# Transformer block: self-attention, cross-attention and gated feed-forward, with layer norms

A Trainium2 kernel in raw Bass, and a series of changes to it. Each change is traced through the code, then its result is given.

The kernel runs three passes over the batches: self-attention `sa`, cross-attention `ca` and the feed-forward pass `ff`, with `x_sa` and `x_ca` in DRAM between them. `over_batches` peels each pass into `FILL`, `START`, a `Fori` loop of `STEADY` iterations, `LAST` and `DRAIN`, so that one iteration works on the previous, current and next batch. In the attention passes small products called units alternate between the two banks of `unit_ps`; PE computes a unit, ACT copies its high part out (for an `o` unit partitions 64 to 127, for a `wo` unit nothing), DVE finishes it and raises `unit_done`, and PE waits for the unit two places earlier before it reuses a bank. Matrix products use a high and a low float32r part of each operand, while scores, transposed probabilities and head outputs pass through `s_ps`, `pt_ps` and `o_sum`. Explicit counting semaphores order the engines, and SP issues the loads and stores.

## The inputs

The reference program's inputs, by name, type and shape:

~~~text
x: float32 [32, 256, 256]
ctx_768: float32 [32, 256, 192]
L0_xattn_ln1_g: float32 [256]
L0_xattn_ln1_b: float32 [256]
L0_xattn_ln2_g: float32 [256]
L0_xattn_ln2_b: float32 [256]
L0_xattn_ln3_g: float32 [256]
L0_xattn_ln3_b: float32 [256]
L0_xattn_sa_wq: float32 [256, 1024]
L0_xattn_sa_wk: float32 [256, 1024]
L0_xattn_sa_wv: float32 [256, 1024]
L0_xattn_sa_wo: float32 [1024, 256]
L0_xattn_sa_bo: float32 [256]
L0_xattn_ca_wq: float32 [256, 1024]
L0_xattn_ca_wk: float32 [192, 1024]
L0_xattn_ca_wv: float32 [192, 1024]
L0_xattn_ca_wo: float32 [1024, 256]
L0_xattn_ca_bo: float32 [256]
L0_xattn_ff_w1: float32 [256, 2048]
L0_xattn_ff_b1: float32 [2048]
L0_xattn_ff_w2: float32 [1024, 256]
L0_xattn_ff_b2: float32 [256]
~~~

## The kernel

This version passes the check below.

~~~python
from contextlib import ExitStack
import concourse.bass as bass
from concourse import mybir
F32 = mybir.dt.float32
F32R = mybir.dt.float32r
ALU = mybir.AluOpType
ACT = mybir.ActivationFunctionType
AX_X = mybir.AxisListType.X
P = 128
D = 256
DK = D // P
S = 256
IT = S // P
H = 16
DH = 64
DA = H * DH
PAIRS = H // 2
HALF = PAIRS // 2
LEAD = 2
RING = 4
T_LAG, O_LAG, A_LAG = 2, 3, 4
X_STEP = PAIRS - LEAD - 1
STAGES = 4
EPS = 1e-5
SCALE = DH ** -0.5
DFF = 4 * D
FT = DFF // P
WCOLS = 2048
FILL, START, STEADY, LAST, DRAIN = ("nxt",), ("cur", "nxt"), ("prv", "cur", "nxt"), ("prv", "cur"), ("prv",)
LEFT, RIGHT = slice(0, DH), slice(DH, 2 * DH)
class Units:
    def __init__(self, x_units, batches):
        self.order = [unit for m in range(PAIRS) for units in units_of(m, x_units) for unit in units]
        self.batches = batches
        self.before_loop = self._size(FILL) + self._size(START)
        self.total = self.before_loop + (batches - 2) * len(self.order) + self._size(LAST) + self._size(DRAIN)
        assert len(self.order) % 2 == 0
    def _size(self, parts):
        return sum(part in parts for _, part in self.order)
    def _ahead(self, t, parts):
        if parts in (FILL, START):
            return self._size(FILL) if parts == START else 0
        if parts == DRAIN:
            return self.total - self._size(DRAIN)
        return self.before_loop
    def _place(self, unit, parts):
        return [u for u, part in self.order if part in parts].index(unit)
    def through(self, t, unit, parts):
        n = self._ahead(t, parts) + self._place(unit, parts) + 1
        return (t - 1) * len(self.order) + n if parts in (STEADY, LAST) else n
    def ahead(self, t, parts):
        n = self._ahead(t, parts)
        return (t - 1) * len(self.order) + n if parts in (STEADY, LAST) else n
    def through_qk(self, t, m, parts):
        if m >= LEAD:
            return self.through(t, ("qk", m), parts)
        before = [u for u, part in self.order if part in (FILL if parts == START else STEADY)]
        return self.ahead(t, parts) - (len(before) - before.index(("qk", m)) - 1)
    def bank(self, unit, parts):
        return (self._ahead(None, parts) + self._place(unit, parts)) % 2
def units_of(m, x_units):
    other = [(("v", 0, 1), "cur"), (("wo", 0, 0), "prv"), (("wo", 0, 1), "prv"), (("v", 1, 0), "cur"),
             (("v", 1, 1), "cur"), (("wo", 1, 0), "prv"), (("wo", 1, 1), "prv"), (("v", 0, 0), "nxt")][m]
    qk = (("qk", m + LEAD), "cur") if m < PAIRS - LEAD else (("qk", m + LEAD - PAIRS), "nxt")
    o = (("o", m - O_LAG), "cur") if m >= O_LAG else (("o", m - O_LAG + PAIRS), "prv")
    x = [(("x", i), "nxt") for i in range(x_units if m == X_STEP else 0)]
    return [other, qk] + x[:1], [o] + x[1:]
def pair_behind(t, m, lag, parts):
    if m >= lag:
        return (t, m - lag) if "cur" in parts else None
    return (t - 1, m - lag + PAIRS) if "prv" in parts else None
def batch_of(t, part):
    return t - 1 if part == "prv" else t if part == "cur" else t + 1
def at_least(eng, sem, value):
    if not (isinstance(value, int) and value <= 0):
        eng.wait_ge(sem, value)
def over_batches(eng, batches, iteration, unroll=1):
    iteration(-1, FILL, 1)
    iteration(0, START, 0)
    with eng.Fori(1, batches - unroll, unroll) as t:
        for i in range(unroll):
            iteration(t + i if i else t, STEADY, (1 + i) % 2)
    iteration(batches - 1, LAST, 1)
    iteration(batches, DRAIN, 0)
def block_kernel(nc, x, ctx, ln1_g, ln1_b, ln2_g, ln2_b, ln3_g, ln3_b, sa_wq, sa_wk, sa_wv, sa_wo, sa_bo,
                 ca_wq, ca_wk, ca_wv, ca_wo, ca_bo, ff_w1, ff_b1, ff_w2, ff_b2, out):
    B = x.shape[0]
    DC = ctx.shape[2]
    stack = ExitStack()
    with stack:
        def sb(name, shape, dt=F32):
            return stack.enter_context(nc.sbuf_tensor(name, shape, dt))
        def psum(name, shape):
            return stack.enter_context(nc.psum_tensor(name, shape, F32))
        def sem(name):
            return stack.enter_context(nc.semaphore(name))
        x_sa = nc.dram_tensor("x_sa_dram", (B, S, D), F32).ap()
        x_ca = nc.dram_tensor("x_ca_dram", (B, S, D), F32).ap()
        s_ps = psum("s_ps", [P, 2, 2, IT * S])
        pt_ps = psum("pt_ps", [P, 2, 2 * S])
        unit_ps = psum("unit_ps", [P, 2, 2 * S])
        w_hi = sb("w_hi", [P, 4, WCOLS], F32R)
        w_lo = sb("w_lo", [P, 4, WCOLS], F32R)
        w_stage = sb("w_stage", [P, STAGES, WCOLS])
        ln_gain = sb("ln_gain", [P, 3, D])
        ln_bias = sb("ln_bias", [P, 3, D])
        b1_col = sb("b1_col", [P, 2 * FT])
        out_bias = sb("out_bias", [P, 3, D])
        ident = sb("ident", [P, P])
        neg_half = sb("neg_half", [P, IT])
        eps = sb("eps", [P, IT])
        x_ln = sb("x_ln", [P, IT, D])
        x_n = sb("x_n", [P, IT, D])
        ctx_in = sb("ctx_in", [P, IT, DK * P])
        x_res = sb("x_res", [P, IT, D])
        x_rb = sb("x_rb", [P, IT, D])
        x_out = sb("x_out", [P, IT, D])
        bn = sb("bn", [P, IT, 6])
        mean_var = sb("mean_var", [P, IT, 2])
        var_eps = sb("var_eps", [P, IT])
        rstd = sb("rstd", [P, IT])
        hT_hi = sb("hT_hi", [P, 2, DK, S], F32R)
        hT_lo = sb("hT_lo", [P, 2, DK, S], F32R)
        qk_hi = sb("qk_hi", [P, RING, 2, S], F32R)
        qk_lo = sb("qk_lo", [P, RING, 2, S], F32R)
        v_hl = sb("v_hl", [P, IT, H, 2 * DH], F32R)
        probs = sb("probs", [P, 2, 2 * IT, S])
        neg_max = sb("neg_max", [P, 2, 2 * IT])
        row_sum = sb("row_sum", [P, 2, 2 * IT])
        row_inv = sb("row_inv", [P, 2, 2 * IT])
        pT_hi = sb("pT_hi", [P, 2, 2, 2 * S], F32R)
        pT_lo = sb("pT_lo", [P, 2, 2, 2 * S], F32R)
        o_lo = sb("o_lo", [DH, 2, 2 * S])
        o_sum = sb("o_sum", [P, 2, S])
        hid = o_sum
        a_hi = sb("a_hi", [P, PAIRS, S], F32R)
        a_lo = sb("a_lo", [P, PAIRS, S], F32R)
        gate = sb("gate", [P, 2, S])
        const_ready = sem("const_ready")
        ident_zero = sem("ident_zero")
        param_ld = sem("param_ld")
        stage_ld = [sem(f"stage_ld{i}") for i in range(STAGES)]
        w_hi_done = sem("w_hi_done")
        w_done = sem("w_done")
        class NormSemaphores:
            def __init__(self, name):
                self.x_ld = sem(f"{name}_x_ld")
                self.res_ld = sem(f"{name}_res_ld")
                self.stored = sem(f"{name}_stored")
                self.bn_done = sem(f"{name}_bn_done")
                self.stats_done = sem(f"{name}_stats_done")
                self.scaled = sem(f"{name}_scaled")
                self.eps_done = sem(f"{name}_eps_done")
                self.rstd_ready = sem(f"{name}_rstd_ready")
                self.ln_done = sem(f"{name}_ln_done")
                self.x_full = sem(f"{name}_x_full")
                self.x_hi = sem(f"{name}_x_hi")
                self.xrb_done = sem(f"{name}_xrb_done")
        class AttentionPass(NormSemaphores):
            def __init__(self, name, norm, x_in, x_to, has_ctx, weights, w0, before):
                super().__init__(name)
                self.norm, self.x_in, self.x_to, self.weights, self.w0, self.before = norm, x_in, x_to, weights, w0, before
                self.has_ctx = has_ctx
                self.kv = 1 if has_ctx else 0
                self.x_parts = [(0, range(DK)), (1, range(DK))] if has_ctx else [(0, range(k, k + 1)) for k in range(DK)]
                self.units = Units(len(self.x_parts), B)
                self.ctx_ld = sem(f"{name}_ctx_ld")
                self.qk_full = sem(f"{name}_qk_full")
                self.qk_hi = sem(f"{name}_qk_hi")
                self.v_full = sem(f"{name}_v_full")
                self.v_hi = sem(f"{name}_v_hi")
                self.s_full = sem(f"{name}_s_full")
                self.max_done = sem(f"{name}_max_done")
                self.exp_done = sem(f"{name}_exp_done")
                self.inv_done = sem(f"{name}_inv_done")
                self.norm_done = sem(f"{name}_norm_done")
                self.pt_full = sem(f"{name}_pt_full")
                self.pt_hi = sem(f"{name}_pt_hi")
                self.pt_lo = sem(f"{name}_pt_lo")
                self.o_full = sem(f"{name}_o_full")
                self.o_bot = sem(f"{name}_o_bot")
                self.a_hi_done = sem(f"{name}_a_hi_done")
                self.a_done = sem(f"{name}_a_done")
                self.wo_full = sem(f"{name}_wo_full")
                self.unit_done = sem(f"{name}_unit_done")
        class FeedForwardPass(NormSemaphores):
            def __init__(self, name, norm, x_in):
                super().__init__(name)
                self.norm, self.x_in, self.has_ctx = norm, x_in, False
                self.x_lo = sem(f"{name}_x_lo")
                self.p_full = sem(f"{name}_p_full")
                self.gate_done = sem(f"{name}_gate_done")
                self.hid_done = sem(f"{name}_hid_done")
                self.u_hi = sem(f"{name}_u_hi")
                self.u_lo = sem(f"{name}_u_lo")
                self.w2_full = sem(f"{name}_w2_full")
                self.y_done = sem(f"{name}_y_done")
        sa = AttentionPass("sa", 0, x, x_sa, False, [(sa_wq, SCALE), (sa_wk, 1.0), (sa_wv, 1.0), (sa_wo, 1.0)], 0, None)
        ca = AttentionPass("ca", 1, x_sa, x_ca, True, [(ca_wq, SCALE), (ca_wk, 1.0), (ca_wv, 1.0), (ca_wo, 1.0)], 4, sa)
        ff = FeedForwardPass("ff", 2, x_ca)
        passes = (sa, ca)
        after = {sa: ca, ca: ff}
        w1_v = ff_w1.rearrange("(k p) n -> p k n", p=P)
        staged = [(w, scale, slot) for ph in passes for slot, (w, scale) in enumerate(ph.weights)]
        staged += [(w1_v[:, 0, :], 1.0, 0), (w1_v[:, 1, :], 1.0, 1), (ff_w2, 1.0, 2)]
        assert DC - P == P // 2
        def w_pieces(n):
            w = staged[n][0]
            if w.shape[0] == P:
                return [(w, slice(0, P), slice(0, WCOLS))]
            if w.shape[0] == DC:
                return [(w[0:P, :], slice(0, P), slice(0, DA)), (w[P:, :], LEFT, slice(DA, 2 * DA)), (w[P:, :], RIGHT, slice(DA, 2 * DA))]
            return [(w.rearrange("(k p) n -> p k n", p=P), slice(0, P), slice(0, WCOLS))]
        def weights_after(ph):
            return range(ph.w0 + 4, min(ph.w0 + 8, len(staged)))
        def tiles(a):
            return a.rearrange("(i p) d -> p i d", p=P)
        def f32(a):
            return a.bitcast(F32)
        block = stack.enter_context(nc.Block())
        @block.sync
        def _(sp):
            def load_weight(n):
                if n >= STAGES:
                    sp.wait_ge(w_done, n - STAGES + 1)
                for w, rows, cols in w_pieces(n):
                    dst = w_stage[rows, n % STAGES, cols]
                    if len(w.shape) == 3:
                        dst = dst.rearrange("p (k n) -> p k n", k=w.shape[1])
                    sp.dma_start(dst, w).then_inc(stage_ld[n % STAGES], 16)
            def load_inputs(ph, b):
                at_least(sp, ph.ln_done, b)
                sp.dma_start(x_ln[:], tiles(ph.x_in[b])).then_inc(ph.x_ld, 16)
                if ph.has_ctx:
                    at_least(sp, ph.x_full, len(ph.x_parts) * b)
                    sp.dma_start(ctx_in[:, :, 0:DC], tiles(ctx[b])).then_inc(ph.ctx_ld, 16)
                    sp.dma_start(ctx_in[:, :, DC:], tiles(ctx[b])[:, :, P:]).then_inc(ph.ctx_ld, 16)
            def attention(ph):
                def iteration(t, parts, _parity):
                    if "nxt" in parts and not (ph.before and parts == FILL):
                        load_inputs(ph, t + 1)
                    if parts == FILL and not ph.before:
                        for n in range(4):
                            load_weight(n)
                    if parts == START:
                        for n in weights_after(ph):
                            load_weight(n)
                    if parts == DRAIN:
                        sp.wait_ge(ph.ln_done, B)
                        load_inputs(after[ph], 0)
                    if "prv" in parts:
                        sp.wait_ge(ph.unit_done, ph.units.through(t, ("wo", 1, 1), parts))
                        sp.dma_start(tiles(ph.x_to[t - 1]), x_out[:]).then_inc(ph.stored, 16)
                        sp.wait_ge(ph.stored, 16 * t)
                    if "cur" in parts:
                        at_least(sp, ph.xrb_done, t)
                        sp.dma_start(x_res[:], tiles(ph.x_in[t])).then_inc(ph.res_ld, 16)
                over_batches(sp, B, iteration)
            for i, (g, b) in enumerate(((ln1_g, ln1_b), (ln2_g, ln2_b), (ln3_g, ln3_b))):
                sp.dma_start(ln_gain[:, i, :], g.unsqueeze(0).broadcast_to([P, D])).then_inc(param_ld, 16)
                sp.dma_start(ln_bias[:, i, :], b.unsqueeze(0).broadcast_to([P, D])).then_inc(param_ld, 16)
            sp.dma_start(b1_col[:], ff_b1.rearrange("(k p) -> p k", p=P),
                             allow_slow_non_contiguous=True).then_inc(param_ld, 16)
            for i, b in enumerate((sa_bo, ca_bo, ff_b2)):
                sp.dma_start(out_bias[:, i, :], b.unsqueeze(0).broadcast_to([P, D])).then_inc(param_ld, 16)
            for ph in passes:
                attention(ph)
            def iteration(t, parts, _parity):
                if "nxt" in parts and parts != FILL:
                    load_inputs(ff, t + 1)
                if "prv" in parts:
                    sp.wait_ge(ff.y_done, IT * t)
                    sp.dma_start(tiles(out[t - 1]), x_out[:]).then_inc(ff.stored, 16)
                    sp.wait_ge(ff.stored, 16 * t)
                if "cur" in parts:
                    at_least(sp, ff.xrb_done, t)
                    sp.dma_start(x_res[:], tiles(x_ca[t])).then_inc(ff.res_ld, 16)
            over_batches(sp, B, iteration, unroll=2)
            sp.wait_ge(ff.stored, 16 * B)
        @block.tensor
        def _(pe):
            def three(a_hi, a_lo, b_hi, b_lo):
                return [(a_hi, b_hi), (a_hi, b_lo), (a_lo, b_hi)]
            def product(dst, terms, start=True, stop=True):
                for n, (a, b) in enumerate(terms):
                    last = nc.tensor.matmul(dst, a, b, start=start and n == 0, stop=stop and n == len(terms) - 1)
                return last
            def attention(ph):
                def scores(t, m, parts):
                    g = t * PAIRS + m
                    r = m % RING
                    pe.wait_ge(ph.unit_done, ph.units.through_qk(t, m, parts))
                    at_least(pe, ph.exp_done, g - 1)
                    for it in range(IT):
                        rows = slice(it * P, (it + 1) * P)
                        for n, (q, k) in enumerate(((qk_hi, qk_hi), (qk_hi, qk_lo), (qk_lo, qk_hi))):
                            for hd, part in enumerate((LEFT, RIGHT)):
                                last = nc.tensor.matmul(s_ps[:, m % 2, hd, it * S:(it + 1) * S], q[part, r, 0, rows],
                                                        k[part, r, 1, :], start=n == 0, stop=n == 2)
                    last.then_inc(ph.s_full, 1)
                def transpose_probs(t, m):
                    g = t * PAIRS + m
                    pe.wait_ge(ph.norm_done, g + 1)
                    at_least(pe, ph.pt_lo, g)
                    for hd in range(2):
                        for jt in range(IT):
                            for it in range(IT):
                                last = nc.tensor.transpose(pt_ps[:, hd, jt * S + it * P:jt * S + (it + 1) * P],
                                                           probs[:, m % 2, hd * IT + it, jt * P:(jt + 1) * P], ident[:])
                    last.then_inc(ph.pt_full, 1)
                def projection(slot, cols, side, tokens):
                    terms = []
                    for k in range(DK):
                        w = slice(k * DA + cols.start, k * DA + cols.stop)
                        if side == 1 and k == DK - 1:
                            terms += [(w_hi[:, slot, w], hT_hi[:, side, k, tokens]), (w_lo[LEFT, slot, w], hT_hi[LEFT, side, k, tokens])]
                        else:
                            terms += three(w_hi[:, slot, w], w_lo[:, slot, w], hT_hi[:, side, k, tokens], hT_lo[:, side, k, tokens])
                    return terms
                def run_unit(t, parts, unit, part):
                    b = batch_of(t, part)
                    if unit[0] in ("qk", "v") and part == "nxt":
                        pe.wait_ge(ph.unit_done, ph.units.through(t, ("x", len(ph.x_parts) - 1), parts))
                    bank = unit_ps[:, ph.units.bank(unit, parts), :]
                    at_least(pe, ph.unit_done, ph.units.through(t, unit, parts) - 2)
                    if unit[0] == "qk":
                        m = unit[1]
                        if parts == FILL and m == 0:
                            pe.wait_ge(w_done, ph.w0 + 2)
                        cols = slice(m * P, (m + 1) * P)
                        product(bank[:, 0:S], projection(0, cols, 0, slice(0, S)))
                        product(bank[:, S:2 * S], projection(1, cols, ph.kv, slice(0, S))).then_inc(ph.qk_full, 1)
                    elif unit[0] == "wo":
                        _, half, it = unit
                        pe.wait_ge(ph.a_done, b * PAIRS + (half + 1) * HALF)
                        rows = slice(it * P, (it + 1) * P)
                        product(bank[:, 0:D],
                                [term for m in range(half * HALF, (half + 1) * HALF)
                                 for term in three(a_hi[:, m, rows], a_lo[:, m, rows], w_hi[:, 3, m * D:(m + 1) * D],
                                                   w_lo[:, 3, m * D:(m + 1) * D])]).then_inc(ph.wo_full, 1)
                    elif unit[0] == "o":
                        m = unit[1]
                        pe.wait_ge(ph.pt_lo, b * PAIRS + m + 1)
                        for hd in range(2):
                            for n, (jt, pT) in enumerate((jt, pT) for jt in range(IT) for pT in (pT_hi, pT_lo)):
                                last = nc.tensor.matmul(bank[:, hd * S:(hd + 1) * S], v_hl[:, jt, 2 * m + hd, :],
                                                        pT[:, m % 2, hd, jt * S:(jt + 1) * S], start=n == 0, stop=n == 3)
                        last.then_inc(ph.o_full, 1)
                    elif unit[0] == "v":
                        _, c, jt = unit
                        if parts == FILL and jt == 0:
                            pe.wait_ge(w_done, ph.w0 + 3)
                        rows = slice(jt * P, (jt + 1) * P)
                        cols = slice(c * HALF * P, (c + 1) * HALF * P)
                        product(bank, [(h, w) for w, h in projection(2, cols, ph.kv, rows)]).then_inc(ph.v_full, 1)
                    else:
                        i = unit[1]
                        side, chunks = ph.x_parts[i]
                        if side == 1:
                            pe.wait_ge(ph.ctx_ld, 32 * (b + 1))
                        elif i == 0:
                            pe.wait_ge(ph.ln_done, b + 1)
                        src = (x_n, ctx_in)[side]
                        for n, k in enumerate(chunks):
                            for it in range(IT):
                                last = nc.tensor.transpose(bank[:, n * S + it * P:n * S + (it + 1) * P],
                                                           src[:, it, k * P:(k + 1) * P], ident[:])
                        last.then_inc(ph.x_full, 1)
                def iteration(t, parts, _parity):
                    if parts == FILL and ph.before:
                        pe.wait_ge(ph.before.unit_done, ph.before.units.total)
                    if parts == START:
                        pe.wait_ge(w_done, ph.w0 + 4)
                    for m in range(PAIRS):
                        before, behind = units_of(m, len(ph.x_parts))
                        if "cur" in parts:
                            scores(t, m, parts)
                        for unit in before:
                            if unit[1] in parts:
                                run_unit(t, parts, *unit)
                        if pair := pair_behind(t, m, T_LAG, parts):
                            transpose_probs(*pair)
                        for unit in behind:
                            if unit[1] in parts:
                                run_unit(t, parts, *unit)
                over_batches(pe, B, iteration)
            pe.wait_ge(const_ready, 3)
            for ph in passes:
                attention(ph)
            def hidden(t, m, parity):
                g = t * FT + m
                if m == 0:
                    pe.wait_ge(ff.x_lo, t + 1)
                at_least(pe, ff.hid_done, g - 3)
                for half in range(2):
                    cols = slice(half * DFF + m * P, half * DFF + (m + 1) * P)
                    last = product(s_ps[:, m % 4 // 2, m % 2, half * S:(half + 1) * S],
                                   [term for k in range(DK) for term in three(w_hi[:, k, cols], w_lo[:, k, cols],
                                                                              hT_hi[:, parity, k, :], hT_lo[:, parity, k, :])])
                last.then_inc(ff.p_full, 1)
            def down(b, m):
                pe.wait_ge(ff.u_lo, b * FT + m + 1)
                if m == 0:
                    at_least(pe, ff.y_done, IT * b)
                for it, bank in enumerate((unit_ps[:, 0, :], unit_ps[:, 1, :])):
                    rows = slice(it * P, (it + 1) * P)
                    last = product(bank[:, 0:D], three(a_hi[:, m, rows], a_lo[:, m, rows],
                                                       w_hi[:, 2, m * D:(m + 1) * D], w_lo[:, 2, m * D:(m + 1) * D]),
                                   start=m == 0, stop=m == FT - 1)
                    if m == FT - 1:
                        last.then_inc(ff.w2_full, 1)
            def iteration(t, parts, parity):
                if parts == START:
                    pe.wait_ge(w_done, len(staged))
                for m in range(FT):
                    if "cur" in parts:
                        hidden(t, m, parity)
                    if m == FT - 2 and "nxt" in parts:
                        pe.wait_ge(ff.ln_done, t + 2)
                        for k in range(DK):
                            for it in range(IT):
                                last = nc.tensor.transpose(pt_ps[:, 0, k * S + it * P:k * S + (it + 1) * P],
                                                           x_n[:, it, k * P:(k + 1) * P], ident[:])
                        last.then_inc(ff.x_full, 1)
                    if m < 2 and "prv" in parts:
                        down(t - 1, m + FT - 2)
                    if m >= 2 and "cur" in parts:
                        down(t, m - 2)
            over_batches(pe, B, iteration, unroll=2)
        @block.scalar
        def _(act):
            def split_weight(n):
                act.wait_ge(stage_ld[n % STAGES], 16 * sum(len(w_pieces(k)) for k in range(n % STAGES, n + 1, STAGES)))
                _, scale, slot = staged[n]
                nc.scalar.activation(w_hi[:, slot, :], w_stage[:, n % STAGES, :], ACT.Copy, scale=scale).then_inc(w_hi_done, 1)
            def attention(ph):
                def split_probs(t, m):
                    act.wait_ge(ph.pt_full, t * PAIRS + m + 1)
                    nc.scalar.copy(pT_hi[:, m % 2, :, :], pt_ps[:]).then_inc(ph.pt_hi, 1)
                def split_heads(t, m, parts):
                    done = ph.units.ahead(t, parts) if m == PAIRS - A_LAG else ph.units.through(t, ("o", m), parts)
                    act.wait_ge(ph.unit_done, done)
                    nc.scalar.copy(a_hi[:, m, :], o_sum[:, m % 2, :]).then_inc(ph.a_hi_done, 1)
                def exponentials(t, m):
                    act.wait_ge(ph.max_done, t * PAIRS + m + 1)
                    for r in range(2 * IT):
                        op = nc.scalar.activation(probs[:, m % 2, r, :], s_ps[:, m % 2, r // IT, r % IT * S:(r % IT + 1) * S],
                                                  ACT.Exp, bias=neg_max[:, m % 2, r:r + 1],
                                                  accum_out=row_sum[:, m % 2, r:r + 1])
                    op.then_inc(ph.exp_done, 1)
                def split_unit(t, parts, unit, part):
                    b = batch_of(t, part)
                    bank = unit_ps[:, ph.units.bank(unit, parts), :]
                    if unit[0] == "qk":
                        act.wait_ge(ph.qk_full, b * PAIRS + unit[1] + 1)
                        nc.scalar.copy(qk_hi[:, unit[1] % RING, :, :], bank.rearrange("p (a s) -> p a s", a=2)).then_inc(ph.qk_hi, 1)
                    elif unit[0] == "o":
                        act.wait_ge(ph.o_full, b * PAIRS + unit[1] + 1)
                        nc.scalar.copy(o_lo[:, unit[1] % 2, :], bank[DH:P, :]).then_inc(ph.o_bot, 1)
                    elif unit[0] == "v":
                        _, c, jt = unit
                        act.wait_ge(ph.v_full, 4 * b + 2 * c + jt + 1)
                        nc.scalar.copy(v_hl[:, jt, c * PAIRS:(c + 1) * PAIRS, LEFT],
                                       bank.rearrange("p (h d) -> p h d", d=DH)).then_inc(ph.v_hi, 1)
                    elif unit[0] == "x":
                        i = unit[1]
                        side, chunks = ph.x_parts[i]
                        act.wait_ge(ph.x_full, len(ph.x_parts) * b + i + 1)
                        nc.scalar.copy(hT_hi[:, side, chunks.start:chunks.stop, :],
                                       bank[:, 0:len(chunks) * S].rearrange("p (k s) -> p k s", s=S)).then_inc(ph.x_hi, 1)
                def iteration(t, parts, _parity):
                    if parts == FILL and not ph.before:
                        for n in range(4):
                            split_weight(n)
                    for m in range(PAIRS):
                        before, behind = units_of(m, len(ph.x_parts))
                        if pair := pair_behind(t, m, 1, parts):
                            exponentials(*pair)
                        if pair := pair_behind(t, m, A_LAG, parts):
                            split_heads(t, pair[1], parts)
                        for unit in before:
                            if unit[1] in parts:
                                split_unit(t, parts, *unit)
                        if pair := pair_behind(t, m, T_LAG, parts):
                            split_probs(*pair)
                        for unit in behind:
                            if unit[1] in parts:
                                split_unit(t, parts, *unit)
                        if parts == DRAIN and m < 3:
                            if m == 0:
                                act.wait_ge(ph.unit_done, ph.units.through(B - 1, ("qk", PAIRS - 1), LAST))
                            split_weight(weights_after(ph)[m])
                        if parts == DRAIN and m == PAIRS - 1 and len(weights_after(ph)) > 3:
                            act.wait_ge(ph.unit_done, ph.units.total)
                            split_weight(weights_after(ph)[3])
                over_batches(act, B, iteration)
            act.wait_ge(param_ld, 16 * 10)
            for ph in passes:
                attention(ph)
            def gelu(t, m):
                g = t * FT + m
                act.wait_ge(ff.p_full, g + 1)
                at_least(act, ff.hid_done, g - 1)
                nc.scalar.activation(gate[:, m % 2, :], s_ps[:, m % 4 // 2, m % 2, S:2 * S], ACT.Gelu,
                                     bias=b1_col[:, FT + m:FT + m + 1]).then_inc(ff.gate_done, 1)
            def hidden_hi(t, m):
                act.wait_ge(ff.hid_done, t * FT + m + 1)
                nc.scalar.copy(a_hi[:, m, :], hid[:, m % 2, :]).then_inc(ff.u_hi, 1)
            def iteration(t, parts, parity):
                for m in range(FT):
                    if "cur" in parts:
                        gelu(t, m)
                        if m:
                            hidden_hi(t, m - 1)
                        if m == FT - 1:
                            hidden_hi(t, m)
                    if m == FT - 2 and "nxt" in parts:
                        act.wait_ge(ff.x_full, t + 2)
                        nc.scalar.copy(hT_hi[:, 1 - parity, :, :], pt_ps[:, 0, :].rearrange("p (k s) -> p k s", s=S)).then_inc(ff.x_hi, 1)
            over_batches(act, B, iteration, unroll=2)
        @block.vector
        def _(dve):
            def split_weight(n):
                dve.wait_ge(w_hi_done, n + 1)
                _, scale, slot = staged[n]
                nc.vector.scalar_tensor_tensor(w_lo[:, slot, :], w_stage[:, n % STAGES, :], scale, f32(w_hi[:, slot, :]),
                                               ALU.mult, ALU.subtract).then_inc(w_done, 1)
            def norm_statistics(ph, b):
                dve.wait_ge(ph.x_ld, 16 * (b + 1))
                for it in range(IT):
                    op = nc.vector.bn_stats(bn[:, it, :], x_ln[:, it, :])
                op.then_inc(ph.bn_done, 1)
            def norm_moments(ph, b):
                for it in range(IT):
                    op = nc.vector.bn_aggr(mean_var[:, it, :], bn[:, it, :])
                op.then_inc(ph.stats_done, 1)
                dve.wait_ge(ph.stats_done, b + 1)
                for it in range(IT):
                    op = nc.vector.scalar_tensor_tensor(x_n[:, it, :], x_ln[:, it, :], mean_var[:, it, 0:1], ln_gain[:, ph.norm, :],
                                                        ALU.subtract, ALU.mult)
                op.then_inc(ph.scaled, 1)
            def normalise(ph, b):
                dve.wait_ge(ph.scaled, b + 1)
                dve.wait_ge(ph.rstd_ready, b + 1)
                for it in range(IT):
                    op = nc.vector.scalar_tensor_tensor(x_n[:, it, :], x_n[:, it, :], rstd[:, it:it + 1], ln_bias[:, ph.norm, :],
                                                        ALU.mult, ALU.add)
                op.then_inc(ph.ln_done, 1)
            def attention(ph):
                def maxima(t, m):
                    dve.wait_ge(ph.s_full, t * PAIRS + m + 1)
                    nc.vector.tensor_reduce(neg_max[:, m % 2, :], s_ps[:, m % 2, :, :].rearrange("p h (i j) -> p (h i) j", j=S),
                                            AX_X, ALU.max, negate=True).then_inc(ph.max_done, 1)
                def invert_sums(t, m):
                    dve.wait_ge(ph.exp_done, t * PAIRS + m + 1)
                    nc.vector.reciprocal(row_inv[:, m % 2, :], row_sum[:, m % 2, :]).then_inc(ph.inv_done, 1)
                def split_probs(t, m):
                    dve.wait_ge(ph.pt_hi, t * PAIRS + m + 1)
                    nc.vector.tensor_tensor(pT_lo[:, m % 2, :, :], pt_ps[:], f32(pT_hi[:, m % 2, :, :]),
                                            ALU.subtract).then_inc(ph.pt_lo, 1)
                def finish_unit(t, parts, unit, part):
                    b = batch_of(t, part)
                    bank = unit_ps[:, ph.units.bank(unit, parts), :]
                    if unit[0] == "qk":
                        r = unit[1] % RING
                        dve.wait_ge(ph.qk_hi, b * PAIRS + unit[1] + 1)
                        op = nc.vector.tensor_tensor(qk_lo[:, r, :, :], bank.rearrange("p (a s) -> p a s", a=2),
                                                     f32(qk_hi[:, r, :, :]), ALU.subtract)
                    elif unit[0] == "o":
                        g = b * PAIRS + unit[1]
                        dve.wait_ge(ph.o_bot, g + 1)
                        at_least(dve, ph.a_done, g - 1)
                        for hd, part in enumerate((LEFT, RIGHT)):
                            cols = slice(hd * S, (hd + 1) * S)
                            op = nc.vector.tensor_tensor(o_sum[part, unit[1] % 2, :], bank[LEFT, cols], o_lo[:, unit[1] % 2, cols], ALU.add)
                    elif unit[0] == "v":
                        _, c, jt = unit
                        dve.wait_ge(ph.v_hi, 4 * b + 2 * c + jt + 1)
                        heads = slice(c * PAIRS, (c + 1) * PAIRS)
                        op = nc.vector.tensor_tensor(v_hl[:, jt, heads, RIGHT], bank.rearrange("p (h d) -> p h d", d=DH),
                                                     f32(v_hl[:, jt, heads, LEFT]), ALU.subtract)
                    elif unit[0] == "x":
                        i = unit[1]
                        side, chunks = ph.x_parts[i]
                        dve.wait_ge(ph.x_hi, len(ph.x_parts) * b + i + 1)
                        for n, k in enumerate(chunks):
                            half = side == 1 and k == DK - 1
                            rows = RIGHT if half else slice(0, P)
                            dst = hT_hi if half else hT_lo
                            op = nc.vector.tensor_tensor(dst[rows, side, k, :], bank[rows, n * S:(n + 1) * S],
                                                         f32(hT_hi[rows, side, k, :]), ALU.subtract)
                    else:
                        _, half, it = unit
                        dve.wait_ge(ph.wo_full, 4 * b + 2 * half + it + 1)
                        if half == 0:
                            dve.wait_ge(ph.xrb_done, b + 1)
                            op = nc.vector.tensor_tensor(x_out[:, it, :], bank[:, 0:D], x_rb[:, it, :], ALU.add)
                        else:
                            dve.wait_ge(ph.unit_done, ph.units.through(t, ("wo", 0, it), parts))
                            op = nc.vector.tensor_tensor(x_out[:, it, :], bank[:, 0:D], x_out[:, it, :], ALU.add)
                    op.then_inc(ph.unit_done, 1)
                def iteration(t, parts, _parity):
                    prepared = parts == FILL and ph.before
                    for m in range(PAIRS):
                        before, behind = units_of(m, len(ph.x_parts))
                        if m == 2 and "nxt" in parts and not prepared:
                            dve.wait_ge(ph.bn_done, t + 2)
                        if "cur" in parts:
                            maxima(t, m)
                        if m == 2 and "nxt" in parts and not prepared:
                            norm_moments(ph, t + 1)
                        if pair := pair_behind(t, m, 1, parts):
                            invert_sums(*pair)
                        for unit in before:
                            if unit[1] in parts:
                                finish_unit(t, parts, *unit)
                        if m == 1 and "nxt" in parts and not prepared:
                            norm_statistics(ph, t + 1)
                        if m == 3 and "nxt" in parts and not prepared:
                            normalise(ph, t + 1)
                            if parts == FILL:
                                for n in range(4):
                                    split_weight(n)
                        if pair := pair_behind(t, m, T_LAG, parts):
                            split_probs(*pair)
                        for unit in behind:
                            if unit[1] in parts:
                                finish_unit(t, parts, *unit)
                        if parts == DRAIN and m < 3:
                            split_weight(weights_after(ph)[m])
                        if parts == DRAIN and m == 3:
                            norm_statistics(after[ph], 0)
                            dve.wait_ge(after[ph].bn_done, 1)
                            norm_moments(after[ph], 0)
                        if parts == DRAIN and m == HALF:
                            normalise(after[ph], 0)
                        if parts == DRAIN and m == PAIRS - 1 and len(weights_after(ph)) > 3:
                            split_weight(weights_after(ph)[3])
                over_batches(dve, B, iteration)
            dve.wait_ge(param_ld, 16 * 10)
            for ph in passes:
                attention(ph)
            def gated(t, m):
                g = t * FT + m
                dve.wait_ge(ff.gate_done, g + 1)
                at_least(dve, ff.u_lo, g - 1)
                nc.vector.scalar_tensor_tensor(hid[:, m % 2, :], s_ps[:, m % 4 // 2, m % 2, 0:S], b1_col[:, m:m + 1],
                                               gate[:, m % 2, :], ALU.add, ALU.mult).then_inc(ff.hid_done, 1)
            def iteration(t, parts, parity):
                for m in range(FT):
                    nxt = "nxt" in parts and parts != FILL
                    if m == 3 and nxt:
                        dve.wait_ge(ff.bn_done, t + 2)
                    if "cur" in parts:
                        gated(t, m)
                    if m == 3 and nxt:
                        norm_moments(ff, t + 1)
                    if m == 1 and "prv" in parts:
                        dve.wait_ge(ff.xrb_done, t)
                        for it, bank in enumerate((unit_ps[:, 0, :], unit_ps[:, 1, :])):
                            dve.wait_ge(ff.w2_full, IT * (t - 1) + it + 1)
                            nc.vector.tensor_tensor(x_out[:, it, :], bank[:, 0:D], x_rb[:, it, :], ALU.add).then_inc(ff.y_done, 1)
                    if m == 2 and nxt:
                        norm_statistics(ff, t + 1)
                    if m == 4 and nxt:
                        normalise(ff, t + 1)
                    if m == FT - 2 and "nxt" in parts:
                        dve.wait_ge(ff.x_hi, t + 2)
                        nc.vector.tensor_tensor(hT_lo[:, 1 - parity, :, :], pt_ps[:, 0, :].rearrange("p (k s) -> p k s", s=S),
                                                f32(hT_hi[:, 1 - parity, :, :]), ALU.subtract).then_inc(ff.x_lo, 1)
            over_batches(dve, B, iteration, unroll=2)
        @block.gpsimd
        def _(pool):
            nc.gpsimd.memset(neg_half[:], -0.5).then_inc(const_ready, 1)
            nc.gpsimd.memset(eps[:], EPS).then_inc(const_ready, 1)
            nc.gpsimd.memset(ident[:], 0.0).then_inc(ident_zero, 1)
            pool.wait_ge(ident_zero, 1)
            nc.gpsimd.affine_select(out=ident[:], in_=ident[:], compare_op=ALU.not_equal, fill=1.0, base=0,
                                    pattern=[[-1, P]], channel_multiplier=1).then_inc(const_ready, 1)
            pool.wait_ge(const_ready, 3)
            pool.wait_ge(param_ld, 16 * 10)
            def deviation(ph, b):
                pool.wait_ge(ph.stats_done, b + 1)
                nc.gpsimd.tensor_tensor(var_eps[:], mean_var[:, :, 1], eps[:], ALU.add).then_inc(ph.eps_done, 1)
                pool.wait_ge(ph.eps_done, b + 1)
                nc.gpsimd.tensor_tensor(rstd[:], var_eps[:], neg_half[:], ALU.pow).then_inc(ph.rstd_ready, 1)
            def residual(ph, b, bias):
                pool.wait_ge(ph.res_ld, 16 * (b + 1))
                nc.gpsimd.tensor_tensor(x_rb[:], x_res[:], out_bias[:, bias:bias + 1, :].broadcast_to([P, IT, D]),
                                        ALU.add).then_inc(ph.xrb_done, 1)
            def attention(ph):
                def split_heads(b, m):
                    pool.wait_ge(ph.a_hi_done, b * PAIRS + m + 1)
                    nc.gpsimd.tensor_tensor(a_lo[:, m, :], o_sum[:, m % 2, :], f32(a_hi[:, m, :]), ALU.subtract).then_inc(ph.a_done, 1)
                def normalise(t, m):
                    pool.wait_ge(ph.inv_done, t * PAIRS + m + 1)
                    nc.gpsimd.tensor_tensor(probs[:, m % 2, :, :], probs[:, m % 2, :, :],
                                            row_inv[:, m % 2, :].unsqueeze(2).broadcast_to([P, 2 * IT, S]),
                                            ALU.mult).then_inc(ph.norm_done, 1)
                def iteration(t, parts, _parity):
                    for m in range(PAIRS):
                        if pair := pair_behind(t, m, 1, parts):
                            normalise(*pair)
                        if pair := pair_behind(t, m, A_LAG, parts):
                            split_heads(*pair)
                        if m == 0 and "prv" in parts:
                            residual(ph, t - 1, ph.norm)
                        if m == 2 and "nxt" in parts and not (ph.before and parts == FILL):
                            deviation(ph, t + 1)
                        if m == 3 and parts == DRAIN:
                            deviation(after[ph], 0)
                over_batches(pool, B, iteration)
            for ph in passes:
                attention(ph)
            def hidden_lo(t, m):
                pool.wait_ge(ff.u_hi, t * FT + m + 1)
                nc.gpsimd.tensor_tensor(a_lo[:, m, :], hid[:, m % 2, :], f32(a_hi[:, m, :]), ALU.subtract).then_inc(ff.u_lo, 1)
            def iteration(t, parts, parity):
                for m in range(FT):
                    if "cur" in parts:
                        hidden_lo(t, m)
                    if m == 5 and "cur" in parts:
                        residual(ff, t, 2)
                    if m == 3 and "nxt" in parts and parts != FILL:
                        deviation(ff, t + 1)
            over_batches(pool, B, iteration, unroll=2)
_INS = ["x", "ctx_768"] + ["L0_xattn_" + n for n in (
    "ln1_g ln1_b ln2_g ln2_b ln3_g ln3_b sa_wq sa_wk sa_wv sa_wo sa_bo ca_wq ca_wk ca_wv ca_wo ca_bo "
    "ff_w1 ff_b1 ff_w2 ff_b2").split()]
def kernel(**inputs):
    import numpy as _np
    import concourse.bacc as _bacc
    from concourse import mybir as _mybir
    from concourse.bass_utils import run_bass_kernel_spmd as _run
    nc = _bacc.Bacc("TRN2", target_bir_lowering=False, num_devices=1)
    arrays, args = {}, []
    for name in _INS:
        a = _np.ascontiguousarray(inputs[name])
        arrays[f"in_{name}_dram"] = a
        args.append(nc.dram_tensor(f"in_{name}_dram", a.shape, _mybir.dt.from_np(a.dtype), kind="ExternalInput").ap())
    shape = arrays["in_x_dram"].shape
    args.append(nc.dram_tensor("out_dram", shape, F32, kind="ExternalOutput").ap())
    block_kernel(nc, *args)
    r = _run(nc, [arrays], core_ids=[0])
    return r.results[0]["out_dram"]
~~~

## The check

Each version is built for the chip and then run in the instruction-level simulator with its race detector on. The run must end, and the outputs must be finite and agree with the reference within bounds. A version can fail by a data race (a PSUM bank conflict among them), a semaphore race, a deadlock, NaN or inf, wrong values, a read of memory that it has not written, or a refusal by the build. The simulator fills memory that was never written with NaN and refuses most reads of bytes that still belong to an earlier tile.

## Change 1, to the kernel above

~~~diff
--- before.py
+++ after.py
@@ -678,13 +678,14 @@
             nc.gpsimd.affine_select(out=ident[:], in_=ident[:], compare_op=ALU.not_equal, fill=1.0, base=0,
                                     pattern=[[-1, P]], channel_multiplier=1).then_inc(const_ready, 1)
             pool.wait_ge(const_ready, 3)
-            pool.wait_ge(param_ld, 16 * 10)
             def deviation(ph, b):
                 pool.wait_ge(ph.stats_done, b + 1)
                 nc.gpsimd.tensor_tensor(var_eps[:], mean_var[:, :, 1], eps[:], ALU.add).then_inc(ph.eps_done, 1)
                 pool.wait_ge(ph.eps_done, b + 1)
                 nc.gpsimd.tensor_tensor(rstd[:], var_eps[:], neg_half[:], ALU.pow).then_inc(ph.rstd_ready, 1)
             def residual(ph, b, bias):
+                if ph is sa and isinstance(b, int) and b == 0:
+                    pool.wait_ge(param_ld, 16 * 4)
                 pool.wait_ge(ph.res_ld, 16 * (b + 1))
                 nc.gpsimd.tensor_tensor(x_rb[:], x_res[:], out_bias[:, bias:bias + 1, :].broadcast_to([P, IT, D]),
                                         ALU.add).then_inc(ph.xrb_done, 1)
~~~

The change drops Pool's opening wait for all ten `param_ld` transfers and puts a wait for `16 * 4` in `residual`, under the condition `ph is sa and isinstance(b, int) and b == 0`. Two things are to be checked: whether every row of `out_bias` has landed before a `residual` call reads it, and whether the Pool waits that remain order the first `residual` of `sa` after those transfers.

SP issues ten parameter transfers, each adding 16 to `param_ld`: six for `ln_gain` and `ln_bias`, one for `b1_col` and last the three rows of `out_bias`. Only 160 stands for all three rows, since other transfers can make up 64. The wait inside `residual` therefore does not protect `out_bias`, whether or not its condition holds.

The DVE stream still opens with `dve.wait_ge(param_ld, 16 * 10)`, ahead of `attention(sa)`. Pool's `FILL` iteration of `sa` contains no "prv" work, so no `residual`. At step 2 it calls `deviation(ph, t + 1)` with batch 0 and meets `pool.wait_ge(ph.stats_done, b + 1)`, a wait for 1. That increment sits on a `bn_aggr` in `norm_moments`, which DVE issues after its wait for 160.

The first `residual` of `sa` belongs to a later iteration with "prv", behind that wait on Pool's stream. By then `param_ld` is 160, a wait for 64 passes at once, and each `out_bias` row, written by one transfer, has landed. The `residual` calls of `ca` and `ff` stand further behind on the same stream.

Verdict: it passes the check.

Result: the version passed the check.

## Change 2, to the kernel above

~~~diff
--- before.py
+++ after.py
@@ -63,8 +63,10 @@
              (("v", 1, 1), "cur"), (("wo", 1, 0), "prv"), (("wo", 1, 1), "prv"), (("v", 0, 0), "nxt")][m]
     qk = (("qk", m + LEAD), "cur") if m < PAIRS - LEAD else (("qk", m + LEAD - PAIRS), "nxt")
     o = (("o", m - O_LAG), "cur") if m >= O_LAG else (("o", m - O_LAG + PAIRS), "prv")
-    x = [(("x", i), "nxt") for i in range(x_units if m == X_STEP else 0)]
-    return [other, qk] + x[:1], [o] + x[1:]
+    if m != X_STEP:
+        return [other, qk], [o]
+    x = [(("x", i), "nxt") for i in range(x_units)]
+    return [qk, other] + x[:1], x[1:] + [o]
 def pair_behind(t, m, lag, parts):
     if m >= lag:
         return (t, m - lag) if "cur" in parts else None
@@ -138,6 +140,7 @@
         gate = sb("gate", [P, 2, S])
         const_ready = sem("const_ready")
         ident_zero = sem("ident_zero")
+        norm_ld = sem("norm_ld")
         param_ld = sem("param_ld")
         stage_ld = [sem(f"stage_ld{i}") for i in range(STAGES)]
         w_hi_done = sem("w_hi_done")
~~~

At step `X_STEP` the change places the `qk` unit before `other` and the remaining `x` units before `o`, and it declares a semaphore `norm_ld`. Two things are to be checked: whether the last reads of `hT_hi` and `hT_lo` for the current batch precede the `x` units' writes, and whether all engines agree on the `unit_ps` banks and `unit_done` counts of the new order.

A batch's `qk` and `v` units read `hT_hi` and `hT_lo`. As "cur" work, `v` ends at step 4 and `("qk", 7)` at step 5 is last. PE issues that unit, then `("wo", 1, 0)`, `("x", 0)` and, after `transpose_probs`, `("x", 1)`. ACT's copy into `hT_hi` waits for `x_full`, raised by the unit's last transpose; DVE's write of the low part, into `hT_lo` and in `ca` also into rows 64 to 127 of `hT_hi`, waits for `x_hi` behind that copy. The Trainium skill's TensorE page says matmuls complete in program order and a transpose is a matmul, so both writes follow the reads.

`Units.order` and the loops of PE, ACT and DVE all take their order from `units_of`. A steady iteration still has 26 units, now with `qk 7` at 16, `wo 1 0` at 17, `x 0` at 18, `x 1` at 19 and `o 2` at 20. `bank` follows the parity, so `x 1` waits for 17, the former user of its bank. `FILL` and `START` hold 5 + 19 = 24, also even.

`("o", 4)` stays last in its iteration, so `ahead` in `split_heads` still counts it. `ln_done` comes from step 3, or for batch 0 of `ca` from the `DRAIN` of `sa`, before `x 0` wants it. `norm_ld` brings the declared semaphores to 92 and carries no count.

Verdict: it passes the check.

Result: the version passed the check.

## Change 3, to the kernel above

~~~diff
--- before.py
+++ after.py
@@ -51,11 +51,6 @@
     def ahead(self, t, parts):
         n = self._ahead(t, parts)
         return (t - 1) * len(self.order) + n if parts in (STEADY, LAST) else n
-    def through_qk(self, t, m, parts):
-        if m >= LEAD:
-            return self.through(t, ("qk", m), parts)
-        before = [u for u, part in self.order if part in (FILL if parts == START else STEADY)]
-        return self.ahead(t, parts) - (len(before) - before.index(("qk", m)) - 1)
     def bank(self, unit, parts):
         return (self._ahead(None, parts) + self._place(unit, parts)) % 2
 def units_of(m, x_units):
@@ -286,10 +281,9 @@
                     last = nc.tensor.matmul(dst, a, b, start=start and n == 0, stop=stop and n == len(terms) - 1)
                 return last
             def attention(ph):
-                def scores(t, m, parts):
+                def scores(t, m):
                     g = t * PAIRS + m
                     r = m % RING
-                    pe.wait_ge(ph.unit_done, ph.units.through_qk(t, m, parts))
                     at_least(pe, ph.exp_done, g - 1)
                     for it in range(IT):
                         rows = slice(it * P, (it + 1) * P)
@@ -374,7 +368,7 @@
                     for m in range(PAIRS):
                         before, behind = units_of(m, len(ph.x_parts))
                         if "cur" in parts:
-                            scores(t, m, parts)
+                            scores(t, m)
                         for unit in before:
                             if unit[1] in parts:
                                 run_unit(t, parts, *unit)
~~~

The change removes `through_qk` and the `unit_done` wait that `scores` made with it, leaving the `exp_done` wait at the head of `scores`. Two things are to be checked: whether pairs below `LEAD`, projected in the preceding iteration, are complete in `qk_hi` and `qk_lo` before `scores` reads them, and whether the `unit_done` waits in `run_unit` cover each later pair in `START`, `STEADY` and `LAST`.

`FILL` numbers its units `x 0` to `x 1` as 1 and 2, `qk 0` as 3, `v 0 0` as 4 and `qk 1` as 5. In `run_unit` PE waits for its own number minus 2. At `qk 1` it has waited for 3, so `qk 0` is finished before `scores(0, 0)`. In step 0 of `START`, `v 0 1` is 6 and `qk 2` is 7, whose wait for 5 covers `qk 1` before `scores(0, 1)`. Both pairs below `LEAD` are covered there.

In `START` the "prv" units drop out, so step 1 runs only `qk 3`, number 8, with a wait for 6. Step 2 then opens with `scores(0, 2)`, which reads slot 2 of `qk_lo`. DVE finishes that slot as unit 7, one beyond PE's wait.

The remaining `exp_done` wait asks for 1. ACT's exponentials of pair 0 follow its own `qk 2` copy, which covers `qk_hi`. On DVE they need nothing later than `maxima(0, 0)`, which stands before the `qk_lo` subtraction in step 0. Nothing PE has waited for includes that subtraction, so the second score product can read `qk_lo` while DVE writes it.

Verdict: it fails with a data race.

Result: the version failed with a data race.

~~~text
RaceCondition: Single-core race (core 0)
READ(qk_lo) without proper synchronization with prior op WRITE(qk_lo) which is DVE instruction #20, but this READ is only synchronized with DVE instructions through #19.
Prior Instruction I-5072 : DVE TensorTensor wait:S[sa_qk_hi]>=3 out=[dt.float32r@qk_lo_set+1024:[[2048, 128], [1, 512]]] in=[dt.float32@unit_ps_set:[[1024, 128], [1, 512]], dt.float32@qk_hi_set+1024:[[2048, 128], [1, 512]]] op=AluOpType.subtract  update:S[sa_unit_done]++1
Current Instruction I-371 :  PE Matmult out=[dt.float32@s_ps_set:[[2048, 128], [1, 256]]] in=[dt.float32r@qk_lo_set+1280:[[2048, 64], [1, 256]], dt.float32r@qk_hi_set+1024:[[2048, 64], [1, 128]]] start_tensor_calc=False stop_tensor_calc=False tile_size=(64, 128) tile_position=(0, 0) 
~~~
